# A change to a kernel

A Trainium2 kernel in Tile for eight cores. Each change is traced through the code before it is run; then its result is given, and at the end why.

## The inputs

From the reference program:

~~~python
kernel_name = 'mk_adj_resnorm_d2_adj_r2_ae2b60'
_drawn_inputs = setup_float32
def setup_float32(seed: int=0):
    np.random.seed(seed)
    _w = jnp.asarray
    def _rec_inputs():
        import jax
        import jax.numpy as jnp
        _gk = jax.random.key(0)
        x = -0.000929 + 1 * jax.random.normal(jax.random.fold_in(_gk, 1), (4096, 128), jnp.float32)
        _a = jax.random.bernoulli(jax.random.fold_in(_gk, 2), 0.00390625, (4096, 4096))
        _a = jnp.logical_or(_a, jnp.eye(4096, dtype=bool))
        _af = _a.astype(jnp.float32)
        _af = _af * jax.random.uniform(jax.random.fold_in(_gk, 3), (4096, 4096), jnp.float32, 0.05, 1)
        adj = _af
        return (x, adj)
    x, adj = _rec_inputs()
    def _L0_gnn_setup():
        import jax, jax.numpy as jnp
        import numpy as np
        N = 4096
        H = 128
        key = jax.random.key(0)
        k_x, k_A, k_W = jax.random.split(key, 3)
        x = jax.random.normal(k_x, (N, H), dtype=jnp.float32)
        A = jax.random.uniform(k_A, (N, N), dtype=jnp.float32)
        alpha = jnp.array([0.5], dtype=jnp.float32)
        bound = 1.0 / np.sqrt(H)
        W = jax.random.uniform(k_W, (H, H), dtype=jnp.float32, minval=-bound, maxval=bound)
        b = jnp.zeros((H,), dtype=jnp.float32)
        t = jnp.zeros((1,), dtype=jnp.float32)
        return {'t': t, 'x': x, 'A': A, 'alpha': alpha, 'W': W, 'b': b}
    _L0_gnn_all = _L0_gnn_setup()
    _L0_gnn_in = {k: v for k, v in _L0_gnn_all.items() if k in ('t', 'alpha', 'W', 'b')}
    del _L0_gnn_all
    def _L1_gnn_setup():
        import jax, jax.numpy as jnp
        import numpy as np
        K = 5
        TAU = 0.5
        N = 4096
        IN_DIM = 128
        OUT_DIM = 128
        def _cheb_coeff(k_order: int, tau: float) -> jnp.ndarray:
            ks = jnp.arange(k_order, dtype=jnp.float32)
            x_k = jnp.cos(jnp.pi * (ks + 0.5) / k_order)
            return 2.0 / k_order * jnp.exp(-tau * x_k)
        key = jax.random.key(0)
        k1, k2, k3 = jax.random.split(key, 3)
        x = jax.random.normal(k1, (N, IN_DIM), dtype=jnp.float32)
        laplacian = jax.random.normal(k2, (N, N), dtype=jnp.float32) / np.sqrt(N)
        limit = np.sqrt(6.0 / (IN_DIM + OUT_DIM))
        theta = jax.random.uniform(k3, (K, IN_DIM, OUT_DIM), dtype=jnp.float32, minval=-limit, maxval=limit)
        return {'x': x, 'laplacian': laplacian, 'theta': theta}
    _L1_gnn_all = _L1_gnn_setup()
    _L1_gnn_in = {k: v for k, v in _L1_gnn_all.items() if k in ('theta',)}
    del _L1_gnn_all
    return {'x': x, 'adj': adj, 'L0_gnn_t': _L0_gnn_in['t'], 'L0_gnn_alpha': _L0_gnn_in['alpha'], 'L0_gnn_W': _L0_gnn_in['W'], 'L0_gnn_b': _L0_gnn_in['b'], 'L1_gnn_theta': _L1_gnn_in['theta']}
def setup_float32(seed=0):
    import zlib
    import numpy as np
    out = dict(_drawn_inputs(seed))
    spreads = {'L0_gnn_b': (0.0, 0.1)}
    factors = {}
    for name, (base, spread) in spreads.items():
        noise = np.random.default_rng([zlib.crc32(name.encode()), seed]).standard_normal(out[name].shape)
        drawn = base * np.exp(spread * noise) if base else spread * noise
        out[name] = jnp.asarray(drawn.astype(out[name].dtype))
    for name, factor in factors.items():
        out[name] = (out[name] * factor).astype(out[name].dtype)
    return out
def setup_inputs():
    return {k: jnp.asarray(v).astype(jnp.bfloat16) for k, v in setup_float32(0).items()}
~~~

## The kernel

This version passes the check below.

~~~python
import math
from concourse import bass
from concourse import mybir
NC = 8
P = 128
D = 128
N = 4096
RPC = N // NC
IB = RPC // P
NCH = N // P
K = 5
TAU = 0.5
EPS = 1e-5
BF = mybir.dt.bfloat16
F32 = mybir.dt.float32
ALU = mybir.AluOpType
ACT = mybir.ActivationFunctionType
ENG = mybir.EngineType
def input_shard_spec():
    rows = (("core_a", "core_b", "hbm"), None)
    return {"adj": rows}
NR = NC // 2
LOADS = "A00a A00b X0 A10 A01 X1 A11 A20 A02 X2 A12 A03 X3 A13 b A21 t4 A22 A23 A30 A31 A32 A33 th".split()
COST = {"A": 794, "X": 794, "b": 182, "t4": 182, "th": 728}
def plan(loads=LOADS, first=9866, own_at=15000):
    arrive, t, idx = {}, first, {}
    for n, l in enumerate(loads):
        c = COST.get(l) or COST[l[0]] / (2 if l[-1] in "ab" and len(l) == 4 else 1)
        t += c
        if n == 1:
            t += 240
        if t > own_at and "own" not in arrive:
            t += 397
            arrive["own"] = t + 1600
        arrive[l.rstrip("ab") if len(l) == 4 else l] = t + 1270
        idx[l[:3]] = n
    steps = {}
    def add(name, eng, dur, deps, prio, alloc=False, frees=None, at=0):
        engs = dur if isinstance(dur, dict) else {eng: dur}
        steps[name] = dict(engs=engs, deps=deps, prio=prio, alloc=alloc, frees=frees, at=at)
    PE_V, V_PE, VV = 190, 170, 130
    add(("small",), "v", 140, [], -50, at=13500)
    add(("xd",), "p", 700, [], -30, at=own_at)
    add(("own",), "v", 396, [(("small",), VV), (("xd",), 0)], -50, at=arrive["own"])
    add(("W",), "t", 66, [], 3.5, alloc=True, at=12400)
    add(("Wc",), "s", 158, [(("W",), PE_V)], -60, frees=("W",))
    add(("thp",), "t", 66, [], 6, alloc=True, at=arrive["t4"])
    add(("th4",), "v", 190, [(("thp",), PE_V)], -10, frees=("thp",))
    add(("xm",), "v", 550, [(("xd",), 0)], 4, at=arrive["own"])
    add(("xs",), "p", 100, [(("xm",), 150)], -10)
    for i in range(IB):
        add(("xn", i), "p", 492, [(("xs",), 100)], -10)
    for k in range(K - 1):
        add(("th", k), "v", 100, [], 50 - k, at=arrive["th"])
    for R in range(NR):
        if R < 2:
            add(("X", R), "v", 335, [], -40, at=arrive[f"X{R}"])
        else:
            add(("X", R), "p", 976, [], -40, at=arrive[f"X{R}"])
    for i in range(IB):
        for R in range(NR):
            n = idx[f"A{i}{R}"]
            add(("T", i, R), "t", 528, [], n - 1.5, alloc=True, at=arrive[f"A{i}{R}"])
            add(("V", i, R), None, {"v": 598, "s": 904}, [(("T", i, R), PE_V)], n, frees=("T", i, R))
            deps = [(("V", i, R), V_PE), (("X", R), V_PE)]
            if i == 3 and R == 0:
                deps.append((("dg", 0), V_PE))
            if R:
                deps.append((("m", i, R - 1), 0))
            add(("m", i, R), "t", 540, deps, max(n, idx[f"X{R}"]))
        last = ("m", i, NR - 1)
        c = -100 + i
        add(("ab", i), "v", 263, [(last, PE_V), (("own",), VV)], c)
        add(("dg", i), "v", 186, [(last, PE_V), (("small",), VV), (("ab", i), 0)], c)
        add(("i1", i), "v", 70, [(("dg", i), VV)], c + 5)
        add(("i2", i), "v", 75, [(("i1", i), VV)], c + 5)
        add(("i3", i), "v", 70, [(("i2", i), VV)], c + 5)
        add(("tt", i), "t", 66, [(("ab", i), V_PE)], c, alloc=True)
        add(("tc", i), "s", 158, [(("tt", i), PE_V)], c, frees=("tt", i))
        add(("w", i), "t", 66, [(("tc", i), V_PE), (("Wc",), V_PE)], c, alloc=True)
        add(("u", i), "v", 263, [(("w", i), PE_V), (("i3", i), VV)], c, frees=("w", i))
        add(("z", i), "v", 202, [(("u", i), VV), (("xn", i), VV)], c)
        add(("zt", i), "t", 66, [(("z", i), V_PE)], c, alloc=True)
        add(("zc", i), "s", 158, [(("zt", i), PE_V)], c, frees=("zt", i))
        add(("e4", i), "t", 66, [(("zc", i), V_PE), (("th4",), V_PE)], c, alloc=True)
        add(("bs", i), "v", 202, [(("z", i), VV)], c)
        add(("ba", i), "v", 75, [(("bs", i), VV)], c)
        add(("sq", i), "s", 188, [(("ba", i), VV)], c)
        add(("rc", i), "v", 75, [(("sq", i), VV)], c)
        add(("ec", i), "s", 260, [(("e4", i), PE_V), (("rc", i), VV)], c, frees=("e4", i))
        add(("ap", i), "v", 256, [(("rc", i), VV)], c + 20)
        add(("x1", i), "t", 66, [(("ap", i), V_PE)], c, alloc=True)
        add(("xc", i), "s", 158, [(("x1", i), PE_V)], c + 20, frees=("x1", i))
        add(("send", 0, i), "p", 150, [(("ec", i), 100)], c)
    pre = [(0, 0), (1, 0), (0, 1), (1, 1), (0, 2), (1, 2), (2, 0), (2, 1)]
    post = [(0, 3), (1, 3), (2, 2), (2, 3), (3, 0), (3, 1), (3, 2), (3, 3)]
    for s in range(4):
        for i in range(IB):
            dep = [(("fin", s - 2, i), V_PE)] if s > 1 else [(("xc", k), V_PE) for k in range(IB)] if s else []
            if s == 0 and i:
                dep = [(("dg", i), V_PE)]
            add(("base", s, i), "t", 66, dep + [(("xc", i), V_PE), (("th", 3 - s), V_PE)], 1000 + 100 * s + 10 + i / 10)
            for g in range(IB):
                o = (pre + post).index((i, g))
                if s == 0:
                    o = (i // 2) * 8 + g * 2 + i % 2
                o += 10 if o >= 8 else 0
                d = [(("send", s, g), 2250)] + ([(("V", i, R), V_PE) for R in range(NR)] if s == 0 else [])
                for hf in range(2):
                    add(("unit", s, i, g, hf), "t", 264, dep + d, 1000 + 100 * s + o)
            parts = [(("unit", s, i, g, hf), PE_V) for g in range(IB) for hf in range(2)] + [(("base", s, i), PE_V)]
            c = -200 + i
            if s < 3:
                add(("fin", s, i), "v", 263, parts, c)
                add(("send", s + 1, i), "p", 150, [(("fin", s, i), 100)], c)
            else:
                add(("pf", i), "p", 900, [(("fin", 1, i), VV), (("ap", i), VV)], 100 + i, at=0)
                add(("fin", 3, i), "v", 202, parts + [(("pf", i), VV)], c)
                add(("fbs", i), "v", 202, [(("fin", 3, i), VV)], c)
                add(("fba", i), "v", 75, [(("fbs", i), VV)], c)
                add(("fsq", i), "s", 188, [(("fba", i), VV)], c)
                add(("frc", i), "v", 75, [(("fsq", i), VV)], c)
                add(("fap", i), "v", 256, [(("frc", i), VV)], c)
                add(("fsend", i), "p", 150, [(("fap", i), 100)], c)
    free = {"t": 11900, "v": 9500, "s": 12000, "p": 9500}
    ended, order = {}, []
    banks = {f"tp{k}": 0 for k in range(4)} | {"acc3": 0}
    holds = {}
    todo = dict(steps)
    rank = {n: j for j, n in enumerate(steps)}
    while todo:
        best = None
        for name, st in todo.items():
            if any(d not in ended for d, _ in st["deps"]):
                continue
            ready = max([st["at"]] + [ended[d] + l for d, l in st["deps"]])
            bank = None
            if st["alloc"]:
                avail = [(t, k) for k, t in banks.items() if t is not None]
                if not avail:
                    continue
                t, bank = min(avail)
                ready = max(ready, t)
            elif "acc3" in banks and name[:3] in (("unit", 0, 0), ("base", 0, 0)):
                if banks["acc3"] is None:
                    continue
                ready = max(ready, banks["acc3"])
            for e, dur in st["engs"].items():
                begin = max(ready, free[e])
                key = (begin, st["prio"], begin + dur, rank[name])
                if best is None or key < best[0]:
                    best = (key, name, e, begin, dur, bank)
        _, name, e, begin, dur, bank = best
        ended[name] = free[e] = begin + dur
        st = todo.pop(name)
        if bank:
            banks[bank], holds[name] = None, bank
        elif name[:3] in (("unit", 0, 0), ("base", 0, 0)):
            banks.pop("acc3", None)
        if st["frees"]:
            banks[holds[st["frees"]]] = begin + dur + 150
        order.append((begin, name, e, bank))
    order.sort(key=lambda o: o[0])
    return order, ended
def _coeffs():
    return [2.0 / K * math.exp(-TAU * math.cos(math.pi * (k + 0.5) / K)) for k in range(K)]
def kernel(tc, ins, outs):
    nc = tc.nc
    x, adj = ins["x"], ins["adj"]
    W, bvec, alpha, theta = ins["L0_gnn_W"], ins["L0_gnn_b"], ins["L0_gnn_alpha"], ins["L1_gnn_theta"]
    out = outs[0]
    ck = _coeffs()
    LCH = 16
    with (
        tc.sbuf_pool(name="big", bufs=1) as big,
        tc.sbuf_pool(name="sm", bufs=1) as sm,
        tc.sbuf_pool(name="wk", bufs=4) as wk,
        tc.psum_pool(name="aps", bufs=1) as aps,
        tc.manual_schedule(engines={ENG.PE, ENG.DVE, ENG.Activation, ENG.Pool}),
    ):
        A = [[big.tile([P, 2 * RPC], BF, name=f"A{i}_{R}") for R in range(NR)] for i in range(IB)]
        AT = [[big.tile([P, 2, IB, P], BF, name=f"AT{i}_{R}") for R in range(NR)] for i in range(IB)]
        XS = [big.tile([P, 2, 2, 256], BF, name=f"XS{R}") for R in range(NR)]
        WX = D + 2
        xall = [big.tile([P, 2, IB, WX], BF, name=f"xall{R}") for R in range(NR)]
        x_sb = sm.tile([P, IB, D], BF, name="x_sb")
        w_sb = sm.tile([P, D], BF, name="w_sb")
        b_sb = sm.tile([P, D], BF, name="b_sb")
        a_sb = sm.tile([P, 1], BF, name="a_sb")
        th4_sb = sm.tile([P, D], BF, name="th4_sb")
        th_sb = sm.tile([P, K - 1, D], BF, name="th_sb")
        adj_v = adj[:, :].rearrange("(h p q) n -> h q p n", h=2, q=2)
        ident = sm.tile([P, P], BF, name="ident")
        warm = sm.tile([P, P], BF, name="warm")
        eps_t = sm.tile([P, 1], F32, name="eps_t")
        sq = sm.tile([P, 1], F32, name="sq")
        nc.vector.memset(warm[:], 0.0)
        nc.gpsimd.memset(ident[:], 0.0)
        nc.gpsimd.affine_select(
            out=ident[:], in_=ident[:], compare_op=ALU.not_equal, fill=1.0, base=0, pattern=[[-1, P]], channel_multiplier=1
        )
        nc.vector.memset(eps_t[:], EPS)
        for R in range(NR):
            nc.vector.memset(xall[R][:, :, :, D:], 1.0)
        nc.scalar.dma_start(out=w_sb[:], in_=W[:, :])
        nc.scalar.dma_start(out=a_sb[:], in_=alpha[:].partition_broadcast(P))
        nc.scalar.activation(out=sq[:], in_=eps_t[:], func=ACT.Sqrt, bias=eps_t[:, 0:1])
        pid = nc.gpsimd.partition_id()
        def load_a(i, R, c0=0, c1=2 * RPC):
            nc.sync.dma_start(out=A[i][R][:, c0:c1], in_=adj_v[i // 2, i % 2, :, R * 2 * RPC + c0 : R * 2 * RPC + c1])
        def load_x(R):
            nc.sync.dma_start(
                out=XS[R][:],
                in_=x[R * 2 * RPC : (R + 1) * 2 * RPC, :].rearrange("(r h p q) d -> p r h (q d)", r=2, h=2, q=2),
            )
        for l in LOADS:
            if l[0] == "A":
                c0, c1 = {"a": (0, RPC), "b": (RPC, 2 * RPC)}.get(l[3:], (0, 2 * RPC))
                load_a(int(l[1]), int(l[2]), c0, c1)
            elif l[0] == "X":
                load_x(int(l[1]))
            elif l == "b":
                nc.sync.dma_start(out=b_sb[:], in_=bvec[:].partition_broadcast(P))
            elif l == "t4":
                nc.sync.dma_start(out=th4_sb[:], in_=theta[K - 1, :, :])
            else:
                nc.sync.dma_start(out=th_sb[:], in_=theta[: K - 1, :, :].rearrange("k d o -> d k o"))
        wps = aps.tile([P, 512], F32, name="tp0", tag="tp0")
        def filler(n):
            for _ in range(n):
                nc.tensor.matmul(out=wps[:, :P], lhsT=warm[:], rhs=warm[:], start=True, stop=True)
        cen = sm.tile([P, P], BF, name="cen")
        nc.vector.tensor_scalar(out=cen[:], in0=ident[:], scalar1=-1.0 / D, scalar2=None, op0=ALU.add)
        xm_t = sm.tile([P, IB], F32, name="xm_t")
        xcen = sm.tile([P, IB, D], F32, name="xcen")
        filler(26)
        a_f = sm.tile([P, 1], F32, name="a_f")
        oma = sm.tile([P, 1], F32, name="oma")
        xo = sm.tile([P, IB, D], F32, name="xo")
        eall = [big.tile([P, IB, NC, D], BF, name=f"eall{s}") for s in range(4)]
        yall = [big.tile([P, NC, 2, D], BF, name=f"yall{h}") for h in range(2)]
        ths = sm.tile([P, K, D], BF, name="ths")
        wT = sm.tile([P, D], BF, name="wT")
        x1b = sm.tile([P, IB, D], BF, name="x1b")
        x1T = sm.tile([P, RPC], BF, name="x1T")
        e = [sm.tile([P, IB, D], BF, name=f"e{s}") for s in range(4)]
        yb = sm.tile([P, IB, D], BF, name="yb")
        out_v = out[:, :].rearrange("(r h p q) d -> h p r q d", r=NC, h=2, q=2)
        with tc.collective(
            replica_groups=[list(range(NC))],
            shared_outs=[t[:] for t in yall + eall],
            sems=16 + 4,
        ) as cc:
            sem = cc.sems
            acc = {}
            tmp = {}
            bank = None
            def ps_bf():
                return aps.tile([P, 1024], BF, name=bank, tag=bank)
            def ps_f():
                return aps.tile([P, 512], F32, name=bank, tag=bank)
            def work(name, cols, dt=F32):
                return wk.tile([P, cols], dt, name=name, tag=name)
            def small(e):
                nc.vector.tensor_copy(out=a_f[:], in_=a_sb[:])
                nc.vector.tensor_scalar(out=oma[:], in0=a_sb[:], scalar1=-1.0, scalar2=1.0, op0=ALU.mult, op1=ALU.add)
            def own(e):
                nc.vector.tensor_scalar(out=xo[:], in0=x_sb[:], scalar1=oma[:, 0:1], scalar2=None, op0=ALU.mult)
            def T(e, i, R):
                tp = tmp["T", i, R] = ps_bf()
                for rr in range(2):
                    for g in range(IB):
                        c0 = rr * RPC + (g // 2) * 256 + g % 2
                        k = rr * IB + g
                        nc.tensor.transpose(out=tp[:, k * P : (k + 1) * P], in_=A[i][R][:, c0 : c0 + 255 : 2], identity=ident[:])
            def V(e, i, R):
                dst, src = AT[i][R][:].rearrange("p r g f -> p (r g f)"), tmp["T", i, R][:]
                if e == "v":
                    nc.vector.tensor_copy(out=dst, in_=src)
                else:
                    nc.scalar.copy(out=dst, in_=src)
            def xd(e):
                nc.gpsimd.dma_start(
                    out=x_sb[:].rearrange("p (h q) d -> p h (q d)", h=2),
                    in_=x[bass.ds(pid * RPC, RPC), :].rearrange("(h p q) d -> p h (q d)", h=2, q=2),
                )
            def X(e, R):
                eng = nc.vector if e == "v" else nc.gpsimd
                eng.tensor_copy(out=xall[R][:, :, :, :D], in_=XS[R][:].rearrange("p r h (q d) -> p r (h q) d", q=2))
            def W_(e):
                tmp["W"] = ps_bf()
                nc.tensor.transpose(out=tmp["W"][:, :P], in_=w_sb[:], identity=ident[:])
            def Wc(e):
                nc.scalar.copy(out=wT[:], in_=tmp["W"][:, :P])
            def thp(e):
                tmp["thp"] = ps_f()
                nc.tensor.matmul(out=tmp["thp"][:, :D], lhsT=cen[:], rhs=th4_sb[:], start=True, stop=True)
            def xm(e):
                nc.vector.tensor_reduce(out=xm_t[:], in_=x_sb[:], axis=mybir.AxisListType.X, op=ALU.add)
            def xs(e):
                nc.gpsimd.tensor_scalar(out=xm_t[:], in0=xm_t[:], scalar1=-1.0 / D, scalar2=None, op0=ALU.mult)
            def xn(e, i):
                nc.gpsimd.tensor_scalar(out=xcen[:, i, :], in0=x_sb[:, i, :], scalar1=xm_t[:, i : i + 1], scalar2=None, op0=ALU.add)
            def th4(e):
                nc.vector.tensor_scalar(out=ths[:, 4, :], in0=tmp["thp"][:, :D], scalar1=2.0 * ck[4], scalar2=None, op0=ALU.mult)
            def th(e, k):
                nc.vector.tensor_scalar(out=ths[:, k, :], in0=th_sb[:, k, :], scalar1=ck[k], scalar2=None, op0=ALU.mult)
            def m(e, i, R):
                if R == 0:
                    acc[i] = aps.tile([P, 512], F32, name=f"acc{i % 3}", tag=f"acc{i % 3}")
                for rr in range(2):
                    for g in range(IB):
                        nc.tensor.matmul(
                            out=acc[i][:, :WX], lhsT=AT[i][R][:, rr, g, :], rhs=xall[R][:, rr, g, :],
                            start=(R == 0 and rr == 0 and g == 0), stop=(R == NR - 1 and rr == 1 and g == IB - 1),
                        )
            def ab(e, i):
                tmp["ab", i] = work("ab", D, BF)
                nc.vector.scalar_tensor_tensor(
                    out=tmp["ab", i][:], in0=acc[i][:, :D], scalar=a_f[:, 0:1], in1=xo[:, i, :], op0=ALU.mult, op1=ALU.add
                )
            def dg(e, i):
                tmp["dg", i], tmp["inv", i] = work("dg", 1), work("inv", 1)
                nc.vector.tensor_scalar(
                    out=tmp["dg", i][:], in0=acc[i][:, D : D + 1], scalar1=a_f[:, 0:1], scalar2=oma[:, 0:1], op0=ALU.mult, op1=ALU.add
                )
            def i1(e, i):
                d_ = tmp["dg", i][:]
                nc.vector.scalar_tensor_tensor(out=tmp["inv", i][:], in0=d_, scalar=0.0, in1=d_, op0=ALU.is_equal, op1=ALU.add)
            def i2(e, i):
                nc.vector.reciprocal(out=tmp["inv", i][:], in_=tmp["inv", i][:])
            def i3(e, i):
                v_ = tmp["inv", i][:]
                nc.vector.scalar_tensor_tensor(out=v_, in0=tmp["dg", i][:], scalar=0.0, in1=v_, op0=ALU.not_equal, op1=ALU.mult)
            def tt_(e, i):
                tmp["abp", i] = ps_bf()
                nc.tensor.transpose(out=tmp["abp", i][:, :P], in_=tmp["ab", i][:], identity=ident[:])
            def tc_(e, i):
                tmp["abT", i] = work("abT", D, BF)
                nc.scalar.copy(out=tmp["abT", i][:], in_=tmp["abp", i][:, :P])
            def w(e, i):
                tmp["wp", i] = ps_f()
                nc.tensor.matmul(out=tmp["wp", i][:, :D], lhsT=tmp["abT", i][:], rhs=wT[:], start=True, stop=True)
            def u(e, i):
                tmp["u", i] = work("u", D)
                nc.vector.scalar_tensor_tensor(
                    out=tmp["u", i][:], in0=tmp["wp", i][:, :D], scalar=tmp["inv", i][:, 0:1], in1=b_sb[:], op0=ALU.mult, op1=ALU.add
                )
            def z(e, i):
                tmp["z", i] = work("z", D, BF)
                nc.vector.scalar_tensor_tensor(out=tmp["z", i][:], in0=tmp["u", i][:], scalar=0.0, in1=xcen[:, i, :], op0=ALU.max, op1=ALU.add)
            def zt(e, i):
                tmp["zp", i] = ps_bf()
                nc.tensor.transpose(out=tmp["zp", i][:, :P], in_=tmp["z", i][:], identity=ident[:])
            def zc(e, i):
                tmp["zT", i] = work("zT", D, BF)
                nc.scalar.copy(out=tmp["zT", i][:], in_=tmp["zp", i][:, :P])
            def bs(e, i, k="z"):
                tmp["st", i] = work("st", 6)
                nc.vector.bn_stats(out=tmp["st", i][:], in_=tmp[k, i][:])
            def ba(e, i):
                tmp["mv", i], tmp["rs", i] = work("mv", 2), work("rs", 1)
                nc.vector.bn_aggr(out=tmp["mv", i][:], in_=tmp["st", i][:])
            def sq_(e, i):
                nc.scalar.activation(out=tmp["rs", i][:], in_=tmp["mv", i][:, 1:2], func=ACT.Sqrt, bias=eps_t[:, 0:1])
            def rc(e, i):
                nc.vector.reciprocal(out=tmp["rs", i][:], in_=tmp["rs", i][:])
            def ap(e, i, k="z", dst=None):
                nc.vector.tensor_scalar(
                    out=(dst or x1b)[:, i, :], in0=tmp[k, i][:], scalar1=tmp["mv", i][:, 0:1], scalar2=tmp["rs", i][:, 0:1],
                    op0=ALU.subtract, op1=ALU.mult,
                )
            def x1(e, i):
                tmp["xp", i] = ps_bf()
                nc.tensor.transpose(out=tmp["xp", i][:, :P], in_=x1b[:, i, :], identity=ident[:])
            def xc(e, i):
                nc.scalar.copy(out=x1T[:, i * P : (i + 1) * P], in_=tmp["xp", i][:, :P])
            def e4(e, i):
                tmp["ep", i] = ps_f()
                nc.tensor.matmul(out=tmp["ep", i][:, :D], lhsT=tmp["zT", i][:], rhs=ths[:, 4, :], start=True, stop=True)
            def ec(eng, i):
                nc.scalar.activation(out=e[0][:, i, :], in_=tmp["ep", i][:, :D], func=ACT.Copy, scale=tmp["rs", i][:, 0:1])
            def send(eng, s, i):
                inc = cc.remote_dma_broadcast_einops(
                    eall[s][:, i, :, :], e[s][:, i, :], remote_sem=sem[s * 4 + i], repeat="R p f -> S p R f"
                )
                cc.wait_inc(sem[s * 4 + i], inc, acquire=[eall[s][:, i, :, :]])
            group = {}
            def piece(s, i):
                if (s, i) not in group:
                    tag = f"tp{i}" if s % 2 else f"acc{(3, 1, 2, 0)[i]}"
                    group[s, i] = [aps.tile([P, 512], F32, name=tag, tag=tag), 0]
                group[s, i][1] += 1
                return group[s, i][0][:, :D], group[s, i][1] == 1, group[s, i][1] == 9
            def base(eng, s, i):
                o, first, last = piece(s, i)
                nc.tensor.matmul(out=o, lhsT=x1T[:, i * P : (i + 1) * P], rhs=ths[:, 3 - s, :], start=first, stop=last)
            def unit(eng, s, i, g, hf):
                o, first, last = piece(s, i)
                for r in range(4 * hf, 4 * hf + 4):
                    nc.tensor.matmul(
                        out=o, lhsT=AT[i][r // 2][:, r % 2, g, :], rhs=eall[s][:, g, r, :],
                        start=first and r % 4 == 0, stop=last and r % 4 == 3,
                    )
            tt = sm.tile([P, IB, D], F32, name="tt")
            def pf(eng, i):
                nc.gpsimd.tensor_scalar(out=tt[:, i, :], in0=e[2][:, i, :], scalar1=-0.5, scalar2=None, op0=ALU.mult)
                nc.gpsimd.tensor_tensor(out=tt[:, i, :], in0=tt[:, i, :], in1=x1b[:, i, :], op=ALU.add)
            def fin(eng, s, i):
                a = group[s, i][0][:, :D]
                if s == 0:
                    nc.vector.tensor_scalar(out=e[1][:, i, :], in0=a, scalar1=2.0, scalar2=None, op0=ALU.mult)
                elif s == 1:
                    nc.vector.scalar_tensor_tensor(out=e[2][:, i, :], in0=a, scalar=2.0, in1=e[0][:, i, :], op0=ALU.mult, op1=ALU.subtract)
                elif s == 2:
                    nc.vector.scalar_tensor_tensor(out=e[3][:, i, :], in0=e[1][:, i, :], scalar=-0.5, in1=a, op0=ALU.mult, op1=ALU.add)
                else:
                    tmp["z2", i] = work("z2", D)
                    nc.vector.tensor_tensor(out=tmp["z2", i][:], in0=tt[:, i, :], in1=a, op=ALU.add)
            def fsend(eng, i):
                inc = cc.remote_dma_broadcast_einops(yall[i // 2][:, :, i % 2, :], yb[:, i, :], remote_sem=sem[16 + i], repeat="R p f -> S p R f")
                cc.wait_inc(sem[16 + i], inc, acquire=[yall[i // 2][:, :, i % 2, :]])
                if i % 2 == 1:
                    nc.sync.dma_start(out=out_v[i // 2], in_=yall[i // 2][:])
            emit = {
                "small": small, "own": own, "T": T, "V": V, "xd": xd, "X": X, "W": W_, "Wc": Wc, "th4": th4, "th": th, "m": m,
                "ab": ab, "dg": dg, "i1": i1, "i2": i2, "i3": i3, "tt": tt_, "tc": tc_, "w": w, "u": u, "z": z,
                "bs": bs, "ba": ba, "sq": sq_, "rc": rc, "frc": rc, "zt": zt, "zc": zc, "thp": thp, "xm": xm, "xs": xs, "xn": xn, "ap": ap, "x1": x1, "xc": xc, "e4": e4, "ec": ec,
                "send": send, "base": base, "unit": unit, "pf": pf, "fin": fin, "fsend": fsend,
                "fbs": lambda eng, i: bs(eng, i, "z2"), "fba": ba, "fsq": sq_,
                "fap": lambda eng, i: ap(eng, i, "z2", yb),
            }
            for _, (name, *args), eng, bank in plan()[0]:
                emit[name](eng, *args)
~~~

## The check

Each version is built for the chip and then run in the instruction-level simulator with its race detector on. The run must end, and the outputs must be finite and agree with the reference within bounds. A version can fail by a data race, a semaphore race, a deadlock, NaN or inf, wrong values, a read of memory that it has not written, or a refusal by the build. The simulator fills memory that was never written with NaN and refuses most reads of bytes that still belong to an earlier tile. Tile gives a tile its slot at its first write; tiles of one tag take their slots in the order in which the code first writes them, while other ready work may be reordered; a deadlock over slots is found when the kernel is built.

## Change 1, to the kernel above

~~~diff
--- before.py
+++ after.py
@@ -20,9 +20,9 @@
     rows = (("core_a", "core_b", "hbm"), None)
     return {"adj": rows}
 NR = NC // 2
-LOADS = "A00a A00b X0 A10 A01 X1 A11 A20 A02 X2 A12 A03 X3 A13 b A21 t4 A22 A23 A30 A31 A32 A33 th".split()
+LOADS = "A00a A00b A01 A20 X0 A11 A21 X1 A10 A12 X2 A02 A03 X3 A13 A22 b t4 A23 A32 A30 A31 th A33".split()
 COST = {"A": 794, "X": 794, "b": 182, "t4": 182, "th": 728}
-def plan(loads=LOADS, first=9866, own_at=15000):
+def plan(loads=LOADS, first=9866, own_at=18000):
     arrive, t, idx = {}, first, {}
     for n, l in enumerate(loads):
         c = COST.get(l) or COST[l[0]] / (2 if l[-1] in "ab" and len(l) == 4 else 1)
@@ -95,11 +95,13 @@
     pre = [(0, 0), (1, 0), (0, 1), (1, 1), (0, 2), (1, 2), (2, 0), (2, 1)]
     post = [(0, 3), (1, 3), (2, 2), (2, 3), (3, 0), (3, 1), (3, 2), (3, 3)]
     for s in range(4):
+        if s == 3:
+            pre, post = pre[:6], post[:2] + pre[6:] + post[2:]
         for i in range(IB):
             dep = [(("fin", s - 2, i), V_PE)] if s > 1 else [(("xc", k), V_PE) for k in range(IB)] if s else []
             if s == 0 and i:
                 dep = [(("dg", i), V_PE)]
-            add(("base", s, i), "t", 66, dep + [(("xc", i), V_PE), (("th", 3 - s), V_PE)], 1000 + 100 * s + 10 + i / 10)
+            add(("base", s, i), "t", 66, dep + [(("xc", k), V_PE) for k in ((2, 3) if i > 1 and s == 3 else (i,))] + [(("th", 3 - s), V_PE)], 1000 + 100 * s + 10 + i / 10)
             for g in range(IB):
                 o = (pre + post).index((i, g))
                 if s == 0:
@@ -114,9 +116,14 @@
                 add(("fin", s, i), "v", 263, parts, c)
                 add(("send", s + 1, i), "p", 150, [(("fin", s, i), 100)], c)
             else:
-                add(("pf", i), "p", 900, [(("fin", 1, i), VV), (("ap", i), VV)], 100 + i, at=0)
-                add(("fin", 3, i), "v", 202, parts + [(("pf", i), VV)], c)
-                add(("fbs", i), "v", 202, [(("fin", 3, i), VV)], c)
+                if i < 2:
+                    add(("pf", i), "p", 900, [(("fin", 1, i), VV), (("ap", i), VV)], 100 + i, at=0)
+                    add(("fin", 3, i), "v", 202, parts + [(("pf", i), VV)], c)
+                    add(("fbs", i), "v", 202, [(("fin", 3, i), VV)], c)
+                else:
+                    fr = [(("fin", 1, 2), V_PE), (("fin", 1, 3), V_PE), (("xc", 2), V_PE), (("xc", 3), V_PE)]
+                    add(("res", i), "t", 198, dep + fr, 1310)
+                    add(("fbs", i), "v", 220, parts + [(("res", i), PE_V)], c)
                 add(("fba", i), "v", 75, [(("fbs", i), VV)], c)
                 add(("fsq", i), "s", 188, [(("fba", i), VV)], c)
                 add(("frc", i), "v", 75, [(("fsq", i), VV)], c)
@@ -179,7 +186,9 @@
         tc.manual_schedule(engines={ENG.PE, ENG.DVE, ENG.Activation, ENG.Pool}),
     ):
         A = [[big.tile([P, 2 * RPC], BF, name=f"A{i}_{R}") for R in range(NR)] for i in range(IB)]
-        AT = [[big.tile([P, 2, IB, P], BF, name=f"AT{i}_{R}") for R in range(NR)] for i in range(IB)]
+        AT = [[big.tile([P, 2, IB, P], BF, name=f"AT{i}_{R}")[:] for R in range(NR)] for i in range(2)]
+        AT23 = [big.tile([P, 2, 2, IB, P], BF, name=f"AT23_{R}") for R in range(NR)]
+        AT += [[AT23[R][:, k] for R in range(NR)] for k in range(2)]
         XS = [big.tile([P, 2, 2, 256], BF, name=f"XS{R}") for R in range(NR)]
         WX = D + 2
         xall = [big.tile([P, 2, IB, WX], BF, name=f"xall{R}") for R in range(NR)]
@@ -229,6 +238,12 @@
         def filler(n):
             for _ in range(n):
                 nc.tensor.matmul(out=wps[:, :P], lhsT=warm[:], rhs=warm[:], start=True, stop=True)
+        nhalf = sm.tile([P, 5 * 64], BF, name="nhalf")
+        nc.gpsimd.memset(nhalf[:], 0.0)
+        for k in range(2):
+            nc.vector.tensor_scalar(
+                out=nhalf[:, 64 + 128 * k : 128 + 128 * k], in0=ident[:, 64 * k : 64 * k + 64], scalar1=-0.5, scalar2=None, op0=ALU.mult
+            )
         cen = sm.tile([P, P], BF, name="cen")
         nc.vector.tensor_scalar(out=cen[:], in0=ident[:], scalar1=-1.0 / D, scalar2=None, op0=ALU.add)
         xm_t = sm.tile([P, IB], F32, name="xm_t")
@@ -238,7 +253,7 @@
         oma = sm.tile([P, 1], F32, name="oma")
         xo = sm.tile([P, IB, D], F32, name="xo")
         eall = [big.tile([P, IB, NC, D], BF, name=f"eall{s}") for s in range(4)]
-        yall = [big.tile([P, NC, 2, D], BF, name=f"yall{h}") for h in range(2)]
+        yall = [big.tile([P, NC, 2, D], BF, name="yall0")] + [big.tile([P // 2, NC, 2 * D], BF, name=f"yall1{k}") for k in range(2)]
         ths = sm.tile([P, K, D], BF, name="ths")
         wT = sm.tile([P, D], BF, name="wT")
         x1b = sm.tile([P, IB, D], BF, name="x1b")
@@ -249,7 +264,7 @@
         with tc.collective(
             replica_groups=[list(range(NC))],
             shared_outs=[t[:] for t in yall + eall],
-            sems=16 + 4,
+            sems=16 + 3,
         ) as cc:
             sem = cc.sems
             acc = {}
@@ -274,7 +289,7 @@
                         k = rr * IB + g
                         nc.tensor.transpose(out=tp[:, k * P : (k + 1) * P], in_=A[i][R][:, c0 : c0 + 255 : 2], identity=ident[:])
             def V(e, i, R):
-                dst, src = AT[i][R][:].rearrange("p r g f -> p (r g f)"), tmp["T", i, R][:]
+                dst, src = AT[i][R].rearrange("p r g f -> p (r g f)"), tmp["T", i, R][:]
                 if e == "v":
                     nc.vector.tensor_copy(out=dst, in_=src)
                 else:
@@ -357,17 +372,17 @@
                 nc.scalar.copy(out=tmp["zT", i][:], in_=tmp["zp", i][:, :P])
             def bs(e, i, k="z"):
                 tmp["st", i] = work("st", 6)
-                nc.vector.bn_stats(out=tmp["st", i][:], in_=tmp[k, i][:])
+                nc.vector.bn_stats(out=tmp["st", i][:], in_=tmp[k, i][:, :])
             def ba(e, i):
                 tmp["mv", i], tmp["rs", i] = work("mv", 2), work("rs", 1)
                 nc.vector.bn_aggr(out=tmp["mv", i][:], in_=tmp["st", i][:])
             def sq_(e, i):
                 nc.scalar.activation(out=tmp["rs", i][:], in_=tmp["mv", i][:, 1:2], func=ACT.Sqrt, bias=eps_t[:, 0:1])
             def rc(e, i):
-                nc.vector.reciprocal(out=tmp["rs", i][:], in_=tmp["rs", i][:])
+                tmp["rc", i] = nc.vector.reciprocal(out=tmp["rs", i][:], in_=tmp["rs", i][:])
             def ap(e, i, k="z", dst=None):
                 nc.vector.tensor_scalar(
-                    out=(dst or x1b)[:, i, :], in0=tmp[k, i][:], scalar1=tmp["mv", i][:, 0:1], scalar2=tmp["rs", i][:, 0:1],
+                    out=(dst or x1b)[:, i, :], in0=tmp[k, i][:, :], scalar1=tmp["mv", i][:, 0:1], scalar2=tmp["rs", i][:, 0:1],
                     op0=ALU.subtract, op1=ALU.mult,
                 )
             def x1(e, i):
@@ -385,21 +400,27 @@
                     eall[s][:, i, :, :], e[s][:, i, :], remote_sem=sem[s * 4 + i], repeat="R p f -> S p R f"
                 )
                 cc.wait_inc(sem[s * 4 + i], inc, acquire=[eall[s][:, i, :, :]])
+            def x1T_rows(i):
+                if i < 2:
+                    return x1T[:, i * P : (i + 1) * P]
+                return x1T[:].rearrange("p (i f) -> p i f", i=IB)[:, 2:4, (i - 2) * 64 : (i - 1) * 64]
             group = {}
             def piece(s, i):
+                need = 12 if s == 3 and i > 1 else 9
                 if (s, i) not in group:
                     tag = f"tp{i}" if s % 2 else f"acc{(3, 1, 2, 0)[i]}"
                     group[s, i] = [aps.tile([P, 512], F32, name=tag, tag=tag), 0]
                 group[s, i][1] += 1
-                return group[s, i][0][:, :D], group[s, i][1] == 1, group[s, i][1] == 9
+                return group[s, i][0][:, :D], group[s, i][1] == 1, group[s, i][1] == need
             def base(eng, s, i):
                 o, first, last = piece(s, i)
-                nc.tensor.matmul(out=o, lhsT=x1T[:, i * P : (i + 1) * P], rhs=ths[:, 3 - s, :], start=first, stop=last)
+                lhsT = x1T_rows(i) if s == 3 else x1T[:, i * P : (i + 1) * P]
+                nc.tensor.matmul(out=o, lhsT=lhsT, rhs=ths[:, 3 - s, :], start=first, stop=last)
             def unit(eng, s, i, g, hf):
                 o, first, last = piece(s, i)
                 for r in range(4 * hf, 4 * hf + 4):
                     nc.tensor.matmul(
-                        out=o, lhsT=AT[i][r // 2][:, r % 2, g, :], rhs=eall[s][:, g, r, :],
+                        out=o, lhsT=AT23[r // 2][:, :, r % 2, g, (i - 2) * 64 : (i - 1) * 64] if s == 3 and i > 1 else AT[i][r // 2][:, r % 2, g, :], rhs=eall[s][:, g, r, :],
                         start=first and r % 4 == 0, stop=last and r % 4 == 3,
                     )
             tt = sm.tile([P, IB, D], F32, name="tt")
@@ -417,17 +438,39 @@
                 else:
                     tmp["z2", i] = work("z2", D)
                     nc.vector.tensor_tensor(out=tmp["z2", i][:], in0=tt[:, i, :], in1=a, op=ALU.add)
+            def res(eng, i):
+                lo = 128 * (i - 2)
+                for k, (lhsT, rhs) in enumerate([
+                    (x1T_rows(i), ident[:]),
+                    (nhalf[:, lo + 64 : lo + 192], e[2][:, 2, :]),
+                    (nhalf[:, lo : lo + 128], e[2][:, 3, :]),
+                ]):
+                    o, first, last = piece(3, i)
+                    nc.tensor.matmul(out=o, lhsT=lhsT, rhs=rhs, start=first, stop=last)
+            def fbs(eng, i):
+                if i > 1:
+                    tmp["z2", i] = group[3, i][0][:, :D]
+                bs(eng, i, "z2")
             def fsend(eng, i):
-                inc = cc.remote_dma_broadcast_einops(yall[i // 2][:, :, i % 2, :], yb[:, i, :], remote_sem=sem[16 + i], repeat="R p f -> S p R f")
-                cc.wait_inc(sem[16 + i], inc, acquire=[yall[i // 2][:, :, i % 2, :]])
-                if i % 2 == 1:
-                    nc.sync.dma_start(out=out_v[i // 2], in_=yall[i // 2][:])
+                if i < 2:
+                    inc = cc.remote_dma_broadcast_einops(yall[0][:, :, i, :], yb[:, i, :], remote_sem=sem[16], repeat="R p f -> S p R f")
+                    if i == 1:
+                        cc.wait_inc(sem[16], 2 * inc, acquire=[yall[0][:]])
+                        nc.sync.dma_start(out=out_v[0], in_=yall[0][:])
+                    return
+                inc = cc.remote_dma_broadcast_einops(
+                    yall[i - 1][:], yb[:, i, :], remote_sem=sem[15 + i], repeat="R (q p) f -> S p R (q f)", sizes={"q": 2}
+                )
+                cc.wait_inc(sem[15 + i], inc, acquire=[yall[i - 1][:]])
+                nc.sync.dma_start(
+                    out=out_v[1][(i - 2) * 64 : (i - 1) * 64], in_=yall[i - 1][:].rearrange("p r (q f) -> p r q f", q=2)
+                )
             emit = {
                 "small": small, "own": own, "T": T, "V": V, "xd": xd, "X": X, "W": W_, "Wc": Wc, "th4": th4, "th": th, "m": m,
                 "ab": ab, "dg": dg, "i1": i1, "i2": i2, "i3": i3, "tt": tt_, "tc": tc_, "w": w, "u": u, "z": z,
                 "bs": bs, "ba": ba, "sq": sq_, "rc": rc, "frc": rc, "zt": zt, "zc": zc, "thp": thp, "xm": xm, "xs": xs, "xn": xn, "ap": ap, "x1": x1, "xc": xc, "e4": e4, "ec": ec,
                 "send": send, "base": base, "unit": unit, "pf": pf, "fin": fin, "fsend": fsend,
-                "fbs": lambda eng, i: bs(eng, i, "z2"), "fba": ba, "fsq": sq_,
+                "fbs": fbs, "res": res, "fba": ba, "fsq": sq_,
                 "fap": lambda eng, i: ap(eng, i, "z2", yb),
             }
             for _, (name, *args), eng, bank in plan()[0]:
~~~

### Trace

1. The hunks, in order.
- `LOADS` and `own_at`: order of the sync loads, and the position of `xd`, `own`, `xm`.
- `pre`/`post` at s=3: unit order. `base` at s=3, i>1 depends on `xc` 2 and 3.
- s=3 for i=2,3: `pf` and `fin` are dropped; `res` (PE) and an `fbs` reading PSUM are added.
- `AT` for i=2,3 becomes views of `AT23[R]`, [128,2,2,4,128].
- New `nhalf` [128,320] bf16: Pool memset, two DVE writes.
- `yall`: one [128,8,2,128] and two [64,8,256]. Semaphores go from 20 to 19.
- `V`, `bs`, `ap`: indexing only; `rc` stores a return value.
- `x1T_rows`, `need`, `base`, `unit`: interleaved halves of blocks 2 and 3 on tp2 and tp3.
- `res`, `fbs`, `fsend`, `emit`.

2. Loads. Is every tile still loaded once? The new list holds A00a, A00b, A01–A03, A10–A13, A20–A23, A30–A33, X0–X3, b, t4, th. All 25 entries remain. `arrive["own"]` is set once t passes 18000; the loads of 794 from 9866 carry t past that. `idx[l[:3]]` gives A00 its b-half index, which exists.

3. Does the new order deadlock an acc slot? i=0,1,2 take acc0, acc1, acc2; i=3 takes acc0 again. `deps.append((("dg", 0), V_PE))` places m(3,0) after dg(0), and dg(0) comes after ab(0), the other reader of acc[0]. The m of one i are chained by `("m", i, R - 1)`. Stage 0 groups use acc3, acc1, acc2, acc0; those for i=1,2,3 wait for dg(i), and acc3 is entered only when the `banks` model says free. The order is recomputed from dependencies, so A20 before A10 breaks none of them. `xd` needs only `pid`; `xs` and `xn` follow `xm` and `xd` on Pool by dependencies. No cycle appears.

4. The transient tp banks against s=1 groups: base(1,i) waits for all four `xc`. e4(3) needs z, zt, zc; xc(3) needs z, bs, ba, sq, rc, ap, x1, a longer chain, while e4 has priority -97 on PE. So e4(3) is on PE before base(1,·), and `ec` on ACT can release its bank without PE.

5. AT23. V(2,R) writes `AT23[R][:, 0]` as [128,2,4,128], flattened to 1024 contiguous elements, matching the 1024 bf16 of `ps_bf()`. V(3,R) writes k=1. m reads `AT[i][R][:, rr, g, :]`, the same bytes. Stage 3, i=2, r=5, g=1 reads `AT23[2][:, :, 1, 1, 0:64]`, [128,2,64]: columns 0–63 of block 2, then of block 3. For i=3 the columns are 64–127. The partition comes from dim 0 alone and later steps stay inside a row of 2048 elements, which is the SBUF rule of the Trainium skill; TensorE takes a stationary operand of 128 columns in all. Every V ran before stage 0 finished, since those units depend on all `V`.

6. Counting a stage-3 group on tp2. Contributions through `piece(3,2)`: 1 base, 4×2 units, 3 in res, total 12, equal to `need`. Order is free: count 1 starts and count 12 stops. If base is first, start is true on it alone; if res is first, its first matmul starts, its second has count 2. In a unit, `first and r % 4 == 0` limits start to one matmul. So only one clearing write hits the bank. For i<2: 1+8=9, unchanged.

7. Is tp2 free when it is first written at s=3? Base, units and res for i=2 all carry `fin(1,2)`, the last reader of group (1,2). Likewise i=3.

8. `res` values. `nhalf` columns 64–127 hold -0.5·I[:,0:64], 192–255 hold -0.5·I[:,64:128], zeros elsewhere from the memset. i=2: lo=0; `nhalf[:, 64:192]` gives output rows 0–63 = -0.5·e2 block 2 rows 0–63 and zero below; `nhalf[:, 0:128]` gives rows 64–127 = -0.5·e2 block 3 rows 0–63. i=3: lo=128; slices 192:320 and 128:256 give rows 64–127 of each block. Slice 192:320 ends exactly at 320. `x1T_rows(i)` against `ident` returns x1 for those rows. The sum is x1 - 0.5·e2 + a, what `pf` and `fin` computed.

9. Who writes these before reading? e[2][:,2] and [:,3] come from fin(1,2) and fin(1,3), both in `fr`; x1T blocks 2 and 3 from xc(2), xc(3), also there. The Pool memset of `nhalf` precedes the DVE writes in code; Tile orders the overlap. All operands are bf16 in SBUF with fp32 PSUM output.

10. `fbs` for i>1 reads `group[3, i][0][:, :D]` after `parts` and `res`, so after all 12 contributions. VectorE may read one PSUM tensor; `ap` uses it as in0 with [P,1] scalars in SBUF. PE works in another bank then, or Tile waits. `st`, `mv`, `rs` still get eight tiles over four slots, and the first-round readers ended stages earlier.

11. Unit order at s=3: pre+post is (0,0),(1,0),(0,1),(1,1),(0,2),(1,2),(0,3),(1,3),(2,0),(2,1),(2,2)…; all 16 pairs present, so `.index` never fails. Row 0 ends before row 1.

12. fsend for i=0 and 1 shares sem[16]. Could the wait be met early? Its value is `2 * inc`, the sum of both broadcasts, so it passes only when all have landed. The Trainium skill warns against intermediate counts on a shared semaphore; this is the full count. The acquire covers `yall[0][:]`. Would fsend(1) emitted before fsend(0) break this? Yes: the wait would precede a broadcast it needs. In the plan unit (0,3) has o=6 against 7, chain priorities are -200 against -199, and pf(0) follows fin(1,0), which leads fin(1,1) by the same ordering. fsend(0) comes first.

13. Semaphores: stages use 0–15, then 16, 17 (15+2), 18 (15+3). 19 suffice.

14. The split broadcast: source `yb[:, i, :]` as (q p) f with q=2, destination [64, 8, 256] as p R (q f). Sizes agree: 128 = 2·64, 256 = 2·128. Does an SBUF pattern step partitions in a later dim? The Trainium skill warns that such a DMA mis-addresses. Whether the helper cuts q into separate DMAs is not in the printed lines; `sizes={"q": 2}` names exactly this split, so nothing printed shows a fault.

15. Output mapping. `out_v` is h p r q d. yb block 2 row p<64 is q=0, rows 64–127 are q=1 at the same p. `out_v[1][0:64]` is [64,8,2,128], and `p r (q f) -> p r q f` matches it; i=3 covers 64:128. Every output row is written once.

16. Space grows by 4 KiB of yall and 640 bytes of nhalf per partition, on a total near 130 KiB; no pressure.

17. Weighing: slots, counts, values and output rows close. The riskiest new access is the partition-splitting broadcast into `yall[1]` and `yall[2]`; its shapes and `cc.wait_inc(sem[15 + i], inc, acquire=[yall[i - 1][:]])` close what can be seen. Next is the three-dim lhsT, closed by in-row steps. The forecast is a pass, with a remaining risk of a refusal or wrong rows at the broadcast.

Verdict before the run: it passes the check (chance of passing: 80 in 100).

### Result

The version was refused by the build.

~~~text
AssertionError: matmul: the stationary operand (lhsT) lowers to [[512, 128], [128, 2], [1, 64]], which must be a [K, M] pattern with exactly one free dimension (got 3 dims including the partition dim); slice or rearrange lhsT so its free dims merge (the compiler back end: "RHS AP can only have one free dimension")
~~~

## Trying a fix

Step 9 lists operands and steps 5 and 8 accept a two-part lhsT; the build does not. The message's pattern is that of `x1T_rows(i)` for i=2 or 3: rows of 512, then `2:4` as [128, 2], then 64 columns as [1, 64]. Since 128 is not 64·1, the two free dims cannot merge. The line returning `[:, 2:4, (i - 2) * 64 : (i - 1) * 64]` set it off. The stage-3 lhsT in `unit` has the same slip: rows of 2048, [1024, 2], [1, 64]. This repair uses one even step both for a whole block in stages 0–2 and for half of both blocks in stage 3. Interleaving blocks 2 and 3 column by column gives steps 2 and 1. Output row m then is column m//2 of block m%2, so `nhalf` must follow. That already is the row order of `out`, so the q split of the broadcast has to go.

~~~diff
--- before.py
+++ after.py
@@ -188,6 +188,6 @@
         A = [[big.tile([P, 2 * RPC], BF, name=f"A{i}_{R}") for R in range(NR)] for i in range(IB)]
         AT = [[big.tile([P, 2, IB, P], BF, name=f"AT{i}_{R}")[:] for R in range(NR)] for i in range(2)]
-        AT23 = [big.tile([P, 2, 2, IB, P], BF, name=f"AT23_{R}") for R in range(NR)]
-        AT += [[AT23[R][:, k] for R in range(NR)] for k in range(2)]
+        AT23 = [big.tile([P, 2, IB, 2 * P], BF, name=f"AT23_{R}") for R in range(NR)]
+        AT += [[AT23[R][:, :, :, k : k + 255 : 2] for R in range(NR)] for k in range(2)]
         XS = [big.tile([P, 2, 2, 256], BF, name=f"XS{R}") for R in range(NR)]
         WX = D + 2
@@ -239,10 +239,7 @@
             for _ in range(n):
                 nc.tensor.matmul(out=wps[:, :P], lhsT=warm[:], rhs=warm[:], start=True, stop=True)
-        nhalf = sm.tile([P, 5 * 64], BF, name="nhalf")
+        nhalf = sm.tile([P, 2 * P + 2], BF, name="nhalf")
         nc.gpsimd.memset(nhalf[:], 0.0)
-        for k in range(2):
-            nc.vector.tensor_scalar(
-                out=nhalf[:, 64 + 128 * k : 128 + 128 * k], in0=ident[:, 64 * k : 64 * k + 64], scalar1=-0.5, scalar2=None, op0=ALU.mult
-            )
+        nc.vector.tensor_scalar(out=nhalf[:, 1:256:2], in0=ident[:], scalar1=-0.5, scalar2=None, op0=ALU.mult)
         cen = sm.tile([P, P], BF, name="cen")
         nc.vector.tensor_scalar(out=cen[:], in0=ident[:], scalar1=-1.0 / D, scalar2=None, op0=ALU.add)
@@ -254,5 +251,6 @@
         xo = sm.tile([P, IB, D], F32, name="xo")
         eall = [big.tile([P, IB, NC, D], BF, name=f"eall{s}") for s in range(4)]
-        yall = [big.tile([P, NC, 2, D], BF, name="yall0")] + [big.tile([P // 2, NC, 2 * D], BF, name=f"yall1{k}") for k in range(2)]
+        yall = [big.tile([P, NC, 2, D], BF, name="yall0")] + [big.tile([P, NC, D], BF, name=f"yall1{k}") for k in range(2)]
+        out_b = out[:, :].rearrange("(r b p) d -> b p r d", r=NC, b=IB)
         ths = sm.tile([P, K, D], BF, name="ths")
         wT = sm.tile([P, D], BF, name="wT")
@@ -290,5 +288,5 @@
                         nc.tensor.transpose(out=tp[:, k * P : (k + 1) * P], in_=A[i][R][:, c0 : c0 + 255 : 2], identity=ident[:])
             def V(e, i, R):
-                dst, src = AT[i][R].rearrange("p r g f -> p (r g f)"), tmp["T", i, R][:]
+                dst, src = AT[i][R], tmp["T", i, R][:].rearrange("p (r g f) -> p r g f", r=2, g=IB)
                 if e == "v":
                     nc.vector.tensor_copy(out=dst, in_=src)
@@ -390,5 +388,5 @@
                 nc.tensor.transpose(out=tmp["xp", i][:, :P], in_=x1b[:, i, :], identity=ident[:])
             def xc(e, i):
-                nc.scalar.copy(out=x1T[:, i * P : (i + 1) * P], in_=tmp["xp", i][:, :P])
+                nc.scalar.copy(out=x1T_block(i), in_=tmp["xp", i][:, :P])
             def e4(e, i):
                 tmp["ep", i] = ps_f()
@@ -401,8 +399,8 @@
                 )
                 cc.wait_inc(sem[s * 4 + i], inc, acquire=[eall[s][:, i, :, :]])
-            def x1T_rows(i):
+            def x1T_block(i):
                 if i < 2:
                     return x1T[:, i * P : (i + 1) * P]
-                return x1T[:].rearrange("p (i f) -> p i f", i=IB)[:, 2:4, (i - 2) * 64 : (i - 1) * 64]
+                return x1T[:, 254 + i : 509 + i : 2]
             group = {}
             def piece(s, i):
@@ -415,5 +413,5 @@
             def base(eng, s, i):
                 o, first, last = piece(s, i)
-                lhsT = x1T_rows(i) if s == 3 else x1T[:, i * P : (i + 1) * P]
+                lhsT = x1T[:, i * P : (i + 1) * P] if s == 3 else x1T_block(i)
                 nc.tensor.matmul(out=o, lhsT=lhsT, rhs=ths[:, 3 - s, :], start=first, stop=last)
             def unit(eng, s, i, g, hf):
@@ -421,5 +419,5 @@
                 for r in range(4 * hf, 4 * hf + 4):
                     nc.tensor.matmul(
-                        out=o, lhsT=AT23[r // 2][:, :, r % 2, g, (i - 2) * 64 : (i - 1) * 64] if s == 3 and i > 1 else AT[i][r // 2][:, r % 2, g, :], rhs=eall[s][:, g, r, :],
+                        out=o, lhsT=AT23[r // 2][:, r % 2, g, (i - 2) * P : (i - 1) * P] if s == 3 and i > 1 else AT[i][r // 2][:, r % 2, g, :], rhs=eall[s][:, g, r, :],
                         start=first and r % 4 == 0, stop=last and r % 4 == 3,
                     )
@@ -442,6 +440,6 @@
                 lo = 128 * (i - 2)
                 for k, (lhsT, rhs) in enumerate([
-                    (x1T_rows(i), ident[:]),
-                    (nhalf[:, lo + 64 : lo + 192], e[2][:, 2, :]),
+                    (x1T[:, i * P : (i + 1) * P], ident[:]),
+                    (nhalf[:, lo + 1 : lo + 129], e[2][:, 2, :]),
                     (nhalf[:, lo : lo + 128], e[2][:, 3, :]),
                 ]):
@@ -460,10 +458,8 @@
                     return
                 inc = cc.remote_dma_broadcast_einops(
-                    yall[i - 1][:], yb[:, i, :], remote_sem=sem[15 + i], repeat="R (q p) f -> S p R (q f)", sizes={"q": 2}
+                    yall[i - 1][:], yb[:, i, :], remote_sem=sem[15 + i], repeat="R p f -> S p R f"
                 )
                 cc.wait_inc(sem[15 + i], inc, acquire=[yall[i - 1][:]])
-                nc.sync.dma_start(
-                    out=out_v[1][(i - 2) * 64 : (i - 1) * 64], in_=yall[i - 1][:].rearrange("p r (q f) -> p r q f", q=2)
-                )
+                nc.sync.dma_start(out=out_b[i], in_=yall[i - 1][:])
             emit = {
                 "small": small, "own": own, "T": T, "V": V, "xd": xd, "X": X, "W": W_, "Wc": Wc, "th4": th4, "th": th, "m": m,
~~~

Every lhsT is now one even run of 128: step 2 for blocks 2 and 3 in stages 0–2, step 1 in stage 3. `nhalf` holds -0.5 at column 2p+1, and its slices end by 257 of 258. Counts of 12 and 19 semaphores stay; `yall` takes no extra space per partition. The risks are interleaved writes by two engines and a fault the build had not reached, such as the shared wait on sem[16]. A pass is likelier. Chance of passing: 81 in 100.

The patched version passed the check.

The run confirms that the interleaved layout builds and yields right values; the patched version was not run on a chip. It cures the fault. That the q split "has to go" is too strong: the new row order only rules out `(q p)`. Given up are the split push and its 512-byte runs into `out`, now 256 bytes. With all hunks run together, none is proven alone.

## Why change 1 failed

The rule comes from the build's message: the `lhsT` of a plain matmul (no `perf_mode=DoubleRow`) must lower to one partition dimension and exactly one free dimension. In the kernel before the change, `base` and `unit` each sliced a single block, which is one free dim, and that protected these lines. The message does not say whether `base` at s=3 or the first matmul of `res` was refused.

On a chip. The build refuses this version, so no program exists and nothing reaches a chip.

The trace in hindsight. Step 5 went wrong: "later steps stay inside a row of 2048 elements, which is the SBUF rule of the Trainium skill; TensorE takes a stationary operand of 128 columns in all." It took a rule about partitions as permission for two free dims. Step 8 accepted `x1T_rows(i)` for its values, and step 9 checked dtype and memory ("All operands are bf16 in SBUF") but not the free dims. Step 17 repeated the error: "closed by in-row steps".

Every `lhsT` and transpose input of the earlier kernel has one free dim, even the stepped `c0 : c0 + 255 : 2`.

Step 16's "near 130 KiB" is also low: the `big` tiles alone are about 124 KiB, and with `sm` and `wk` the total is roughly 150 KiB. Space is still ample. Step 2 miscounts: `LOADS` has 24 entries before and after the change, not 25, though none is lost.

Step 12's reason for its answer about `fsend(1)` before `fsend(0)` treats the wait as an instruction in place. `cc.wait_inc` here only declares a count, executes nothing and holds no engine, and this core's later accesses of `yall[0]` wait for it.

Step 14 left the partition-splitting broadcast open. The refused build never settled it, and the patched version replaces it with a plain `R p f -> S p R f` push, so its run does not settle it either.

To carry over. When a change feeds a plain matmul's `lhsT` (no `perf_mode=DoubleRow`) from a multi-dimensional slice, write out its [step, count] pairs and check that everything after the partition dim merges into one free dim. Staying in the row and totalling 128 columns is not enough.
